# A change to a kernel

A Trainium2 kernel in raw Bass. Each change is traced through the code before it is run; then its result is given, and at the end why.

## The inputs

From the reference program:

~~~python
kernel_name = 'mk_gps_d1_gnn_r8_f77bd2'
~~~

The reference program's inputs, by name, type and shape:

~~~text
x: float32 [6250, 256]
src: int32 [106250]
dst: int32 [106250]
L0_gnn_W: float32 [8, 256, 32]
L0_gnn_bW: float32 [8, 32]
L0_gnn_a_src: float32 [8, 32]
L0_gnn_a_dst: float32 [8, 32]
L0_gnn_a_bias: float32 [8]
L0_mix_wq: float32 [256, 256]
L0_mix_wk: float32 [256, 256]
L0_mix_wv: float32 [256, 256]
L0_mix_wo: float32 [256, 256]
L0_mix_bo: float32 [256]
L0_mix_ln_k_g: float32 [64]
L0_mix_ln_k_b: float32 [64]
L0_mix_ln_v_g: float32 [64]
L0_mix_ln_v_b: float32 [64]
L0_ffn_Wg: float32 [256, 8]
L0_ffn_bg: float32 [8]
L0_ffn_W1: float32 [8, 256, 1024]
L0_ffn_b1: float32 [8, 1024]
L0_ffn_W2: float32 [8, 1024, 256]
L0_ffn_b2: float32 [8, 256]
~~~

## The kernel

This version passes the check below. Parts that the changes do not touch are left out, as marked.

~~~python
from contextlib import ExitStack
import concourse.bass as bass
from concourse import mybir
F32 = mybir.dt.float32
BF16 = mybir.dt.bfloat16
I32 = mybir.dt.int32
ALU = mybir.AluOpType
ACT = mybir.ActivationFunctionType
AX = mybir.AxisListType
MAXOP = bass.bass_isa.ReduceOp.max
P = 128
N = 6250
D = 256
KD = D // P
NT = 50
NP = NT * P
NPAIR = NT // 2
H, DH = 8, 32
ROW = D + H
WCOL = D + 2 * H
MH, MD = 4, 64
E_REAL = 2 * 50000 + N
EC = 832
EP = EC * P
HC = 32
NHIST = EC // (2 * HC)
WIN = 24
SG = 2
NG = WIN // SG
WSTEP, WLEN = 16, 40
NWROW = (EP - WLEN) // WSTEP + 1
WT = 10
NBUCK = 64
BT = 512 // NBUCK
NE, HID = 8, 1024
XROW = D + NE + 1
NOWHERE = 1 << 20
SPLIT = 9
FC = HID // P
TT = 256
XT = 58
TAIL = N - (N // P) * P
TAIL_T = N // P
EPS = 1e-5
ALPHA = 0.2
LOW, LOWER = -1e29, -1e30
assert NPAIR * 2 == NT and E_REAL <= EP and EC == NHIST * 2 * HC and TAIL_T == NT - 2
class Chain:
    def __init__(self, eng, sem):
        self.eng, self.sem, self.base, self.n = eng, sem, 0, 0
    def step(self, ins):
        self.n += 1
        ins.then_inc(self.sem, 1)
    def wait(self, upto=None):
        self.eng.wait_ge(self.sem, self.base + (self.n if upto is None else upto))
    def link(self, ins):
        self.step(ins)
        self.wait()
    def at(self, base):
        self.base, self.n = base, 0
def gps_layer(nc, x, src, dst, dst_next, gW, gbW, gas, gad, gab, wkvT, wq, woT, bo, lng, lnb, lncol,
              Wg, bg, W1, b1, W2, b2, out):
    ctx = ExitStack()
    def sb(name, shape, dt=F32):
        return ctx.enter_context(nc.sbuf_tensor(name, shape, dt))
    def sem(name):
        return ctx.enter_context(nc.semaphore(name))
    def dram(name, shape, dt=F32):
        return nc.dram_tensor(name, shape, dt, kind="Internal").ap()
    with ctx:
# ... lines 71 to 74 left out
        s2_tab = dram("s2_tab", (NP, H))
# ... lines 76 to 82 left out
        gath = sb("gath", [P, 2, WIN, ROW])
# ... lines 84 to 102 left out
        bg_b = sb("bg_b", [P, NE])
        ordn = sb("ordn", [P, NT, 4], I32)
        deg = sb("deg", [P, NT])
        rowp = sb("rowp", [P, NT])
        small = sb("small", [P, 4, NT])
        ranki = sb("ranki", [P, NT], I32)
        mxrem = sb("mxrem", [P, NT])
        winr = sb("winr", [P, NT], I32)
# ... lines 111 to 115 left out
        gmask = sb("gmask", [P, NT])
        gcumf = sb("gcumf", [P, 2, NPAIR])
        gbase = sb("gbase", [P, 2, NPAIR], I32)
        slots = sb("slots", [P, NT], I32)
        scumf = sb("scumf", [P, 2, NPAIR])
        scum = sb("scum", [P, 2, NPAIR], I32)
        nextra = sb("nextra", [P, 1], I32)
        vare = sb("vare", [P, 2])
        idx = sb("idx", [P, NT + 2, WIN], I32)
        idx_x = sb("idx_x", [P, NT + 2, WIN], I32)
        idxs = sb("idxs", [P, 2, WIN], I32)
        basei = sb("basei", [P, 2], I32)
        s2st = sb("s2st", [P, 2, H])
        rankst = sb("rankst", [P, 2], I32)
        fallf = sb("fallf", [P, 2])
        falls = sb("falls", [P, 1], I32)
        meta = sb("meta", [P, 2, NE + 1])
        metao = sb("metao", [P, 2, NE + 1])
        m_all = sb("m_all", [P, NT, H])
        den_all = sb("den_all", [P, NT, H])
        s2_all = sb("s2_all", [P, NT, H])
        stats = sb("stats", [P, 2, 6])
        mv = sb("mv", [P, 2, 2])
        rs = sb("rs", [P, 2, 2])
        kvr = sb("kvr", [P, 2, 2, 8])
        ez = sb("ez", [P, WIN, H])
# ... lines 142 to 151 left out
        def carve(area, spans):
            at, parts = spans["start"], []
            for n in spans["sizes"]:
                parts.append(area[:, at:at + n])
                at += n
            assert at <= area.shape[1], at
            return parts
# ... lines 159 to 173 left out
        xn, xTs, whs, kvs, kvq = carve(g, dict(start=4000, sizes=[2 * D, 2 * D, 2 * WCOL, 4 * D, 4 * D]))
        xn = xn.rearrange("p (b d) -> p b d", b=2)
        xTs = xTs.rearrange("p (k n) -> p k n", k=KD)
        whs = whs.rearrange("p (b c) -> p b c", b=2)
# ... lines 178 to 205 left out
        w1s, w2s, b1s, b2s, xs_s, xTe, hT = carve(
            g, dict(start=0, sizes=[2 * KD * HID, 2 * FC * D, 2 * FC, 2 * D, 2 * XROW, 2 * KD * TT, FC * TT]))
        w1s = w1s.rearrange("p (s k f) -> p s k f", s=2, k=KD)
        w2s = w2s.rearrange("p (s c n) -> p s c n", s=2, c=FC)
        b1s = b1s.rearrange("p (s c) -> p s c", s=2)
        b2s = b2s.rearrange("p (s n) -> p s n", s=2)
        xs_s = xs_s.rearrange("p (a d) -> p a d", a=2)
        xTe = xTe.rearrange("p (b k n) -> p b k n", b=2, k=KD)
        hT = hT.rearrange("p (c n) -> p c n", c=FC)
        ysb = shared[:, 0:2 * D].rearrange("p (a d) -> p a d", a=2)
        bank = [ctx.enter_context(nc.psum_tensor(f"bank{i}", [P, 512], F32)) for i in range(8)]
        S = {}
        for name in """consts pool_step dve_step dve_end passed act_step weights_in edges_in
            order_seen order_red order_known sort_in next_in sort_step sort_free sort_key sort_ps cur_in sort_placed sort_sent sorted
            hist_oh hist_used deg_ready rowp_ps ohd_ready cnt_ps cnt_used rank_ready ord_stored ord_in win_done
            mx_ready mx_done whs_free bases_free var_ready rstd_ready xn_ready tp_ready xT_ready wh_ps wh_ready
            s2_ready s2_sent s2_free s2_in kv_ps sq_ready kvar_ready krs_ready kn_ready kv_done kvd_ready t1_ps t1_ready
            mix_ps mix_ready mw_in mxs_ready base_ps base_copied base_ready tables_ready lwin_ready lwin_in idx_step
            x_ready x_win_in x_idx_ready x_pass x_done l_ready basei_ready g_blank slots_filled
            y_step lg_done lg_copied v2_ready r2_ready xn2_ready xn2_copied tp2_ready xTr_ready lg_ps x1_sent
            m01_ready pre_ps gap_ready gexp_ready slot_ready bounds_ready xs_blank xs_done xs_in xte_ps xte_ready
            h_ps h_ready y_ps y_ready ys_done ys_free""".split():
            S[name] = sem(name)
        for pass_ in ("x", "l"):
            for name in "f_in ex_in f_ready ex_ready accf_ready acc_ps unit".split():
                S[pass_, name] = sem(f"{pass_}_{name}")
            for name in "idxs_ready gath_in prod".split():
                S[pass_, name] = [sem(f"{pass_}_{name}_a"), sem(f"{pass_}_{name}_b")]
        for name in """wh_stored base_stored baseg_in ew_in ew_used""".split():
            S[name] = [sem(name + "_a"), sem(name + "_b")]
        def apart(eng):
            eng.sem_inc(S["passed"], 1)
        block = ctx.enter_context(nc.Block())
        NLOAD = 16
        unit_bound = NPAIR * (EP // WIN)
        @block.sync
        def _(sp):
            sp.dma_start(bcol, dst.rearrange("(p j) -> p j", j=EC)).then_inc(S["edges_in"], 16)
            sp.dma_start(dnext, dst_next.rearrange("(p j) -> p j", j=EC)).then_inc(S["edges_in"], 16)
            w = lambda o, i: sp.dma_start(o, i).then_inc(S["weights_in"], 16)
            w(wcat[:, :, 0:D], gW.rearrange("(k p) c -> p k c", p=P))
            w(avec[:, 0, :], gas.partition_broadcast(P))
# ... lines 248 to 262 left out
            sp.dma_start(wo_s, woT.rearrange("(k p) c -> p k c", p=P)).then_inc(S["mw_in"], 16)
            sp.wait_ge(S["consts"], 1)
            for i in range(XT // 2):
                sp.dma_start(xs_tab[i * 2 * TT:(i + 1) * 2 * TT, :].rearrange("(a p) c -> p a c", p=P),
# ... lines 267 to 269 left out
            with sp.If(unsorted > 0):
                sp.dma_start(srcc, src.rearrange("(p j) -> p j", j=EC)).then_inc(S["sort_in"], 16)
                sp.dma_start(dstc, dst.rearrange("(p j) -> p j", j=EC)).then_inc(S["sort_in"], 16)
                sp.dma_start(next_tab[0:NP, :].rearrange("(t p) c -> p t c", p=P), ordn[:, :, :]).then_inc(S["next_in"], 16)
                sp.dma_start(next_tab[NP:NP + 1, :], winr[0:1, 0:4]).then_inc(S["next_in"], 16)
                sp.wait_ge(S["win_done"], 16)
                sp.wait_ge(S["sorted"], 1)
                sp.dma_start(win_tab, bass.AP(src_tab.tensor, 0, [[WSTEP, NWROW], [1, WLEN]])).then_inc(S["win_done"], 16)
            sp.wait_ge(S["ord_stored"], 16 * NT)
            sp.dma_start(ordn[:, :, :], ord_tab.rearrange("(t p) c -> p t c", p=P)).then_inc(S["ord_in"], 16)
            sp.sem_inc(S["whs_free"], 1)
            with sp.Fori(0, NPAIR) as i:
                sp.wait_ge(S["wh_ready"], i + 1)
                for b in range(2):
                    sp.dma_start(wh_tab[bass.ds(i * (2 * P) + b * P, P), :], whs[:, b, 0:ROW]).then_inc(S["wh_stored"][b], 16)
                for b in range(2):
                    sp.wait_ge(S["wh_stored"][b], i * 16 + 16)
                sp.sem_inc(S["whs_free"], 1)
            sp.wait_ge(S["s2_sent"], 16 * NT)
            sp.dma_start(s2_all[:, :, :], s2_tab.rearrange("(t p) h -> p t h", p=P)).then_inc(S["s2_in"], 16)
            sp.sem_inc(S["bases_free"], 1)
            with sp.Fori(0, NPAIR) as i:
                sp.wait_ge(S["base_ready"], i + 1)
                for b in range(2):
                    sp.dma_start(base_tab[bass.ds(i * (2 * P) + b * P, P), :], base_s[:, b, :]).then_inc(S["base_stored"][b], 16)
                for b in range(2):
                    sp.wait_ge(S["base_stored"][b], i * 16 + 16)
                sp.sem_inc(S["bases_free"], 1)
            sp.wait_ge(S["bounds_ready"], 1)
            sp.wait_ge(S["slots_filled"], 1)
            ntile = sp.value_load(ebnd[0:1, 1, NE - 1:NE], min_val=1, max_val=XT - 1)
            sp.dma_start(xs_s, xs_tab[0:TT, :].rearrange("(a p) c -> p a c", p=P)).then_inc(S["xs_in"], 16)
# ... lines 302 to 305 left out
        def _(pool):
            def gather(o, table, index):
                return pool.indirect_dma_start(out=o, out_offset=None, in_=table,
                                               in_offset=bass.IndirectOffsetOnAxis(ap=index, axis=0))
            def scatter(table, index, i, **more):
                return pool.indirect_dma_start(out=table, out_offset=bass.IndirectOffsetOnAxis(ap=index, axis=0),
                                               in_=i, in_offset=None, **more)
            pc = Chain(pool, S["pool_step"])
            pc.step(pool.memset(ident[:, :], 0.0))
            pc.step(pool.memset(ltf[:, :], 1.0))
# ... lines 316 to 319 left out
            pc.step(pool.memset(blank[:, XROW - 1:XROW].bitcast(I32), NOWHERE))
            pc.step(pool.iota(iota_i[:, :], pattern=[[1, P]], base=0, channel_multiplier=0))
            pc.link(pool.iota(node_i[:, :], pattern=[[P, NT]], base=0, channel_multiplier=1))
            pc.step(pool.affine_select(out=ident[:, :], in_=ident[:, :], compare_op=ALU.not_equal, fill=1.0,
                                       base=0, pattern=[[-1, P]], channel_multiplier=1))
            pc.step(pool.affine_select(out=ltf[:, :], in_=ltf[:, :], compare_op=ALU.is_gt, fill=0.0,
                                       base=0, pattern=[[1, P]], channel_multiplier=-1))
            pc.link(pool.tensor_copy(iota_f[:, :], iota_i[:, :]))
            pool.tensor_copy(ltb[:, :], ltf[:, :]).then_inc(S["consts"], 1)
            pool.wait_ge(S["order_seen"], 1)
            pool.partition_all_reduce(fallf[:, 1:2], fallf[:, 0:1], P, MAXOP).then_inc(S["order_red"], 1)
            pool.wait_ge(S["order_known"], 1)
            unsorted = pool.value_load(falls[0:1, 0:1], min_val=0, max_val=1)
            with pool.If(unsorted > 0):
                pool.wait_ge(S["next_in"], 32)
                pool.sem_inc(S["sort_free"], 1)
                with pool.Fori(0, EC) as j:
                    pool.wait_ge(S["sort_key"], j + 1)
                    apart(pool)
                    gather(cur, next_tab, key).then_inc(S["cur_in"], 16)
                    pool.wait_ge(S["sort_placed"], j + 1)
                    apart(pool)
                    scatter(next_tab, key, cur).then_inc(S["sort_sent"], 16)
                    scatter(src_tab, place, edge_src).then_inc(S["sort_sent"], 16)
                    pool.wait_ge(S["sort_sent"], j * 32 + 32)
                    pool.sem_inc(S["sort_free"], 1)
                pool.sem_inc(S["sorted"], 1)
            pool.wait_ge(S["rank_ready"], 1)
            for t in range(NT):
                scatter(ord_tab, ranki[:, t:t + 1], ordn[:, t, :]).then_inc(S["ord_stored"], 16)
            def first_phase(i):
                pool.wait_ge(S["s2_ready"], i + 1)
                apart(pool)
                for b in range(2):
                    scatter(s2_tab, rankst[:, b:b + 1], s2st[:, b, :]).then_inc(S["s2_sent"], 16)
                pool.wait_ge(S["s2_sent"], i * 32 + 32)
                pool.sem_inc(S["s2_free"], 1)
            pool.sem_inc(S["s2_free"], 1)
            with pool.Fori(0, SPLIT) as i:
                first_phase(i)
            pool.wait_ge(S["mx_ready"], 1)
            pool.partition_all_reduce(mxrem[:, :], deg[:, :], P, MAXOP).then_inc(S["mx_done"], 1)
            with pool.Fori(SPLIT, NPAIR) as i:
                first_phase(i)
            for b in range(2):
                pool.wait_ge(S["wh_stored"][b], 16 * NPAIR)
            def rows(p, i, b):
                n = pool.value_load(slots[0:1, bass.ds(i * 2 + b, 1)], min_val=1, max_val=WIN)
                for k in range(WIN):
                    with pool.If(n > k):
                        gather(gath[:, b, k, :], wh_tab, idxs[:, b, k:k + 1]).then_inc(S[p, "gath_in"][b], 16)
            pool.wait_ge(S["tables_ready"], 1)
            pool.wait_ge(S["kv_done"], NPAIR + 2)
            pool.wait_ge(S["kn_ready"], NT)
            pool.memset(g, 0.0).then_inc(S["g_blank"], 1)
            pool.wait_ge(S["g_blank"], 1)
            with pool.If(unsorted > 0):
                pool.wait_ge(S["win_done"], 32)
                apart(pool)
            pool.wait_ge(S["win_done"], 16)
            pool.wait_ge(S["lwin_ready"], 1)
            for t in range(NT):
                gather(wina[:, t, :], win_tab, winr[:, t:t + 1]).then_inc(S["lwin_in"], 16)
            nx = pool.value_load(nextra[0:1, 0:1], min_val=0, max_val=EP // WIN)
            with pool.If(nx > 0):
                with pool.Fori(0, nx) as w:
                    pool.wait_ge(S["x_ready"], w + 1)
                    apart(pool)
                    lo = pool.value_load(ctl[0:1, 0:1], min_val=0, max_val=unit_bound)
                    npr = pool.value_load(ctl[0:1, 3:4], min_val=1, max_val=NPAIR)
                    ngr = pool.value_load(ctl[0:1, 2:3], min_val=1, max_val=NT // WT)
                    for gr in range(NT // WT):
                        with pool.If(ngr > gr):
                            for t in range(gr * WT, (gr + 1) * WT):
                                gather(wina[:, t, :], win_tab, winr[:, t:t + 1]).then_inc(S["x_win_in"], 16)
                    pool.wait_ge(S["x_idx_ready"], w + 1)
                    apart(pool)
                    with pool.Fori(0, npr) as i:
                        for b in range(2):
                            pool.wait_ge(S["x", "idxs_ready"][b], i + lo + 1)
                            rows("x", i, b)
                    pool.wait_ge(S["x_done"], w + 1)
                    apart(pool)
            pool.wait_ge(S["l_ready"], 1)
            for b in range(2):
                pool.wait_ge(S["base_stored"][b], 16 * NPAIR)
            with pool.Fori(0, NPAIR) as i:
# ... lines 407 to 409 left out
                pool.wait_ge(S["basei_ready"], i + 1)
                apart(pool)
                for b in range(2):
                    gather(baseg[:, b, :], base_tab, basei[:, b:b + 1]).then_inc(S["baseg_in"][b], 16)
            def x1_out(lo, hi):
                for t in range(lo, hi):
                    scatter(out, ordn[:, t, 0:1], x_all[:, t, :], bounds_check=N - 1, oob_is_err=False).then_inc(S["x1_sent"], 16)
            pool.wait_ge(S["lg_done"], 1)
            x1_out(0, NT // 3)
# ... lines 419 to 439 left out
        def _(act):
            def root(o, i, ready):
                nc.scalar.activation(o, i, ACT.Sqrt).then_inc(ready, 1)
            act.wait_ge(S["var_ready"], 1)
            root(rs[:, :, 1], rs[:, :, 0], S["rstd_ready"])
            def evacuate(i, first=False):
                act.wait_ge(S["tp_ready"], i + 1)
                if not first:
                    act.wait_ge(S["kv_ps"], i * 2)
                pair = bank[5][:, :].rearrange("p (k n) -> p k n", k=KD)
                nc.scalar.copy(xTs, pair).then_inc(S["xT_ready"], 1)
                nc.scalar.copy(xT_all[:, :, bass.ds(i * (2 * P), 2 * P)], pair).then_inc(S["xT_ready"], 1)
            def spreads(i, more=True):
                for b in range(2):
                    act.wait_ge(S["kv_ps"], i * 2 + (b + 1))
                    nc.scalar.activation(kvq[:, b, :], bank[2 + b][:, :], ACT.Square).then_inc(S["sq_ready"], 1)
                if more:
                    act.wait_ge(S["var_ready"], i + 2)
                    root(rs[:, :, 1], rs[:, :, 0], S["rstd_ready"])
                act.wait_ge(S["kvar_ready"], i + 1)
                root(kvr[:, 1, :, :], kvr[:, 0, :, :], S["krs_ready"])
            evacuate(0, True)
# ... lines 462 to 470 left out
            def exponentials(p, u, b):
                act.wait_ge(S[p, "f_in"], u * 2 + (b + 1))
                nc.scalar.activation(es[:, 3, :], es[:, 2, :], ACT.Exp).then_inc(S[p, "f_ready"], 1)
                act.wait_ge(S[p, "ex_in"], u * 2 + (b + 1))
                nc.scalar.activation(ez[:, :, :], ez[:, :, :], ACT.Exp).then_inc(S[p, "ex_ready"], 1)
# ... lines 476 to 490 left out
            def x1_root(i):
                act.wait_ge(S["v2_ready"], i + 1)
                root(rs[:, :, 1], rs[:, :, 0], S["r2_ready"])
            def x1_out(i):
                act.wait_ge(S["xn2_ready"], i + 1)
                nc.scalar.copy(xrow_all[:, bass.ds(i * 2, 2), 0:D], xn2s).then_inc(S["xn2_copied"], 1)
                act.wait_ge(S["tp2_ready"], i + 1)
                nc.scalar.copy(xTr, bank[5][:, :].rearrange("p (k n) -> p k n", k=KD)).then_inc(S["xTr_ready"], 1)
                act.wait_ge(S["xn2_copied"], i + 1)
                act.wait_ge(S["lg_ps"], i + 1)
                nc.scalar.copy(logit[:, bass.ds(i * 2, 2), :], bank[6][:, 0:2 * NE].rearrange("p (b e) -> p b e", b=2)
                               ).then_inc(S["lg_copied"], 1)
# ... lines 503 to 513 left out
            def weights(e, s):
                ew = lambda o, i: act.dma_start(o, i).then_inc(S["ew_in"][s], 16)
                ew(w1s[:, s, :, :], W1[bass.ds(e * D, D), :].rearrange("(k p) f -> p k f", p=P))
                ew(w2s[:, s, :, :], W2[bass.ds(e * HID, HID), :].rearrange("(c p) n -> p c n", p=P))
                ew(b1s[:, s, :], b1[bass.ds(e * P, P), :])
                ew(b2s[:, s, :], b2[bass.ds(e, 1), :].to_broadcast([P, D]))
# ... lines 520 to 523 left out
            def expert(ep, s):
                lo = act.value_load(ebnd[0:1, 0, bass.ds(ep * 2 + s, 1)], min_val=0, max_val=XT - 2)
                hi = act.value_load(ebnd[0:1, 1, bass.ds(ep * 2 + s, 1)], min_val=1, max_val=XT - 1)
                act.wait_ge(S["ew_in"][s], ep * 64 + 64)
                with act.Fori(lo, hi) as i:
                    for c in range(FC):
                        act.wait_ge(S["h_ps"], i * FC + (c + 1))
                        nc.scalar.activation(hT[:, c, :], bank[c % 4][:, 0:TT], ACT.Gelu,
                                             bias=b1s[:, s, c:c + 1]).then_inc(S["h_ready"], 1)
# ... lines 533 to 540 left out
        def _(v):
# ... lines 542 to 544 left out
            def inner_sum(o, i):
                return reduce(o, i, AX.X, ALU.add)
            v.wait_ge(S["edges_in"], 32)
            ch.link(tt(dfall, bcol, dnext, ALU.is_gt))
            ch.link(reduce(fallf[:, 0:1], dfall, AX.X, ALU.max))
            v.sem_inc(S["order_seen"], 1)
            v.wait_ge(S["consts"], 1)
            ch.link(ts(acol, bcol, 7, None, ALU.arith_shift_right))
            ch.link(ts(bcol, bcol, P - 1, None, ALU.bitwise_and))
# ... lines 554 to 630 left out
            v.sem_inc(S["rank_ready"], 1)
            v.wait_ge(S["weights_in"], 16 * NLOAD)
            for s in range(2):
                tmp = kvq[:, :, s * D:(s + 1) * D]
# ... lines 635 to 647 left out
            def x_rows(i):
                return lambda b: x_all[:, bass.ds(i * 2 + b, 1), :].rearrange("p o d -> p (o d)")
            def first_phase(i, now=True, ahead=True):
                if ahead:
                    for b in range(2):
                        ch.step(nc.vector.bn_stats(stats[:, b, :], x_rows(i + 1)(b)))
                    stats_in = ch.n
                if now:
                    v.wait_ge(S["wh_ps"], i + 1)
                    v.wait_ge(S["whs_free"], i + 1)
                    for b in range(2):
                        ch.step(tt(whs[:, b, :], bank[b][:, 0:WCOL], bias1, ALU.add))
                    wh_out = ch.n
                if ahead:
                    ch.wait(stats_in)
                    apart(v)
                    for b in range(2):
                        ch.step(nc.vector.bn_aggr(mv[:, b, :], stats[:, b, :]))
                    aggregated = ch.n
                if now:
                    for b in range(2):
                        v.wait_ge(S["sq_ready"], i * 2 + (b + 1))
                        ch.step(inner_sum(kvr[:, 0, b, :], kvq[:, b, :].rearrange("p (h d) -> p h d", d=MD)))
                    summed = ch.n
                if ahead:
                    ch.wait(aggregated)
                    ch.step(ts(vare[:, :], mv[:, :, 1], EPS, None, ALU.add))
                    var_in = ch.n
                if now:
                    ch.wait(wh_out)
                    v.sem_inc(S["wh_ready"], 1)
                    v.wait_ge(S["s2_free"], i + 1)
                    ch.step(copy(s2st[:, :, :], whs[:, :, ROW:WCOL]))
                    copy(rankst[:, :], ranki[:, bass.ds(i * 2, 2)]).then_inc(S["s2_ready"], 1)
                    ch.wait(summed)
                    ch.step(ts(kvr[:, 0, :, :], kvr[:, 0, :, :], 1.0 / MD, EPS, ALU.mult, ALU.add))
                    kvar_in = ch.n
                if ahead:
                    ch.wait(var_in)
                    nc.vector.reciprocal(rs[:, :, 0], vare[:, :]).then_inc(S["var_ready"], 1)
                if now:
                    ch.wait(kvar_in)
                    nc.vector.reciprocal(kvr[:, 0, :, :], kvr[:, 0, :, :]).then_inc(S["kvar_ready"], 1)
                if ahead:
                    v.wait_ge(S["rstd_ready"], i + 2)
                    if now:
                        v.wait_ge(S["tp_ready"], i + 1)
                    for b in range(2):
                        last = ts(xn[:, b, :], x_rows(i + 1)(b), mv[:, b, 0:1], rs[:, b, 1:2], ALU.subtract, ALU.mult)
                    last.then_inc(S["xn_ready"], 1)
                if now:
                    v.wait_ge(S["krs_ready"], i + 1)
                    v.wait_ge(S["kv_done"], i + 1)
                    for b in range(2):
                        tt(kvs[:, b, :].rearrange("p (h d) -> p h d", d=MD), bank[2 + b][:, :].rearrange("p (h d) -> p h d", d=MD),
                           kvr[:, 1, b, :].unsqueeze(2).to_broadcast([P, 8, MD]), ALU.mult).then_inc(S["kn_ready"], 1)
            first_phase(-1, now=False)
            start, per = ch.base + ch.n, 11
            with v.Fori(0, SPLIT) as i:
                ch.at(i * per + start)
                first_phase(i)
                assert ch.n == per, ch.n
            ch.at(start + SPLIT * per)
            v.wait_ge(S["ord_in"], 16)
            ch.step(copy(rowp[:, :], ordn[:, :, 1]))
            ch.step(copy(deg[:, :], ordn[:, :, 2]))
            ch.step(ts(valid[:, :], ordn[:, :, 0], float(N), None, ALU.is_lt))
            ch.step(nc.vector.memset(m_all[:, :, :], LOW))
            ch.step(nc.vector.memset(den_all[:, :, :], 0.0))
            ch.step(nc.vector.memset(ctlf[:, :], 0.0))
            ch.wait()
            v.sem_inc(S["mx_ready"], 1)
            def windows(c):
                c.link(copy(starti[:, :], rowp[:, :]))
                c.step(ts(winr[:, :], starti[:, :], WSTEP.bit_length() - 1, None, ALU.arith_shift_right))
                for n in range(4):
                    c.step(ts(bits[:, n, :], starti[:, :], n, 1, ALU.arith_shift_right, ALU.bitwise_and))
                c.wait()
                c.link(ts(winr[:, :], winr[:, :], NWROW - 1, None, ALU.min))
            def shifted(c, lo, n_tiles, o):
                tiles = slice(lo, lo + n_tiles)
                cur, other, width = wina, winb, WLEN
                for n in (3, 2, 1, 0):
                    width -= 1 << n
                    to = other[:, tiles, 0:width] if n else o[:, tiles, 0:WIN]
                    take = width if n else WIN
                    c.link(copy(to, cur[:, tiles, 0:take]))
                    apart(v)
                    c.link(nc.vector.copy_predicated(to, bits[:, n, tiles].unsqueeze(2).to_broadcast([P, n_tiles, take]),
                                                     cur[:, tiles, (1 << n):(1 << n) + take]))
                    cur, other = other, cur
                apart(v)
            def slot_groups(c):
                c.link(ts(small[:, 2, :], mxrem[:, :], 1.0, float(WIN), ALU.max, ALU.min))
                c.step(copy(slots[:, :], small[:, 2, :]))
                c.link(ts(small[:, 0, :], small[:, 2, :], float(SG - 1), None, ALU.add))
                c.link(copy(groups[:, :], small[:, 0, :]))
                c.link(ts(groups[:, :], groups[:, :], SG.bit_length() - 1, None, ALU.arith_shift_right))
            def running_sums(c, of_groups, of_slots):
                by_buffer = lambda a: a.rearrange("p (i b) -> p b i", b=2)
                for b in range(2):
                    for sums, at, of in ((gcumf, 5, of_groups), (scumf, 7, of_slots)):
                        c.step(scan(sums[:, b, :], onesf[:, 0:NPAIR], by_buffer(of)[:, b, :], ctlf[:, at + b:at + b + 1], ALU.mult, ALU.add))
                c.wait()
                c.step(copy(ctlf[:, 5:7], gcumf[:, :, NPAIR - 1]))
                c.step(copy(ctlf[:, 7:9], scumf[:, :, NPAIR - 1]))
                c.step(copy(scum[:, :, :], scumf[:, :, :]))
                c.step(tt(gbase[:, :, :], gcumf[:, :, :], by_buffer(groups[:, :]), ALU.subtract))
            windows(ch)
            v.sem_inc(S["lwin_ready"], 1)
            v.wait_ge(S["mx_done"], 1)
            ch.link(reduce(ctlf[:, 3:4], mxrem[:, :], AX.X, ALU.max))
            ch.link(ts(ctlf[:, 3:4], ctlf[:, 3:4], (WIN - 1) / 2 - WIN, 1.0 / WIN, ALU.add, ALU.mult))
            ch.link(ts(ctlf[:, 3:4], ctlf[:, 3:4], 0.0, None, ALU.max))
            ch.link(copy(nextra[:, :], ctlf[:, 3:4]))
            start = ch.base + ch.n
            with v.Fori(SPLIT, NPAIR - 1) as i:
                ch.at(i * per + (start - SPLIT * per))
                first_phase(i)
            ch.at(start + (NPAIR - 1 - SPLIT) * per)
            first_phase(NPAIR - 1, ahead=False)
            v.wait_ge(S["s2_in"], 16)
            ch.wait()
            v.sem_inc(S["tables_ready"], 1)
            v.wait_ge(S["mw_in"], 32)
            v.wait_ge(S["kv_done"], NPAIR + 2)
            per_head = lambda a: a.unsqueeze(1).to_broadcast([P, MH, MD])
            kv, aside = [base_s[:, i, :].rearrange("p (h d) -> p h d", h=MH) for i in range(2)]
            ch.step(nc.vector.memset(kvd, 0.0))
            ch.step(copy(ksum[:, :], bank[7][:, 0:2]))
            ch.link(tt(kv, bank[4][:, 0:D].rearrange("p (h d) -> p h d", h=MH), per_head(lngb[:, 0, 1, :]), ALU.mult))
            for j in range(2):
                ch.step(ts(aside[:, 2 * j:2 * j + 2, :], lngb[:, 1, 1, :].unsqueeze(1).to_broadcast([P, 2, MD]), ksum[:, j:j + 1], None, ALU.mult))
            ch.wait()
# ... lines 782 to 792 left out
            ch.wait()
            v.sem_inc(S["kvd_ready"], 1)
            v.wait_ge(S["t1_ps"], 1)
            ch.link(copy(t1, bank[6][:, :].rearrange("p (k c) -> p k c", k=2)))
            v.sem_inc(S["t1_ready"], 1)
            v.wait_ge(S["mix_ps"], 1)
            ch.link(copy(mixw[:, :, :], bank[7][:, :].rearrange("p (k c) -> p k c", k=2)))
            v.sem_inc(S["mix_ready"], 1)
            start, per = ch.base + ch.n, 5
            with v.Fori(0, NPAIR) as i:
                ch.at(i * per + start)
                v.wait_ge(S["base_ps"], i + 2)
                for b in range(2):
                    ch.step(tt(t1[:, b, :], bank[b][:, 0:D], bo_b[:, :], ALU.add))
                ch.wait()
                v.sem_inc(S["base_copied"], 1)
                v.wait_ge(S["bases_free"], i + 1)
                for b in range(2):
                    ch.step(tt(base_s[:, b, :], t1[:, b, :], x_rows(i)(b), ALU.add))
                ch.wait()
                v.sem_inc(S["base_ready"], 1)
                ch.step(copy(x_all[:, bass.ds(i * 2, 2), :], zeros[:, :].unsqueeze(1).to_broadcast([P, 2, D])))
                assert ch.n == per, ch.n
            ch.at(start + NPAIR * per)
            v.wait_ge(S["lwin_in"], 16 * NT)
            shifted(ch, 0, NT, idx)
            UNIT = 14
            def stage(p, i, b, index):
                copy(idxs[:, b, :], index[:, bass.ds(i * 2 + b, 1), :].rearrange("p o k -> p (o k)")
                     ).then_inc(S[p, "idxs_ready"][b], 1)
            def attend(p, cu, i, u, b, meanwhile=None):
                cu.at(u * (2 * UNIT) + b * UNIT)
                t = i * 2 + b
                one = lambda a: a[:, bass.ds(t, 1), :].rearrange("p o h -> p (o h)")
                ngath = v.value_load(scum[0:1, b, bass.ds(i, 1)], min_val=1, max_val=NT * EP)
                v.wait_ge(S[p, "gath_in"][b], ngath * 16)
                cu.step(ts(pen[:, :], iota_f[:, 0:WIN], deg[:, bass.ds(t, 1)], LOWER, ALU.is_ge, ALU.mult))
                cu.link(tt(ez[:, :, :], gath[:, b, :, D:ROW], s2_all[:, bass.ds(t, 1), :].to_broadcast([P, WIN, H]), ALU.add))
                cu.link(nc.vector.scalar_tensor_tensor(ez[:, :, :], ez[:, :, :], ALPHA, ez[:, :, :], ALU.mult, ALU.max))
                cu.link(tt(ez[:, :, :], ez[:, :, :], pen[:, :].unsqueeze(2).to_broadcast([P, WIN, H]), ALU.add))
# ... lines 833 to 862 left out
            def next_stage(p, i, b, n, index):
                if isinstance(i, int):
                    stage(p, i + 1, b, index)
                else:
                    with v.If(i < n - 1):
                        stage(p, i + 1, b, index)
            cx, ci, cu = Chain(v, S["x_pass"]), Chain(v, S["idx_step"]), Chain(v, S["x", "unit"])
            PASS, IDX = 38, 8
# ... lines 871 to 935 left out
            def nodes(i):
                copy(basei[:, :], ordn[:, bass.ds(i * 2, 2), 0]).then_inc(S["basei_ready"], 1)
            def x1_rows(i):
                ce.at(i * per)
# ... lines 940 to 961 left out
            def x1_norm(i):
                ce.at(i * per + (per - 2))
                v.wait_ge(S["r2_ready"], i + 1)
                v.wait_ge(S["lg_copied"], i + 1)
                for b in range(2):
                    ce.step(ts(xn2s[:, b, :], x_rows(i)(b), mv[:, b, 0:1], rs[:, b, 1:2], ALU.subtract, ALU.mult))
                ce.wait()
                v.sem_inc(S["xn2_ready"], 1)
                assert ce.n == 2, ce.n
            def l_pair(i, first=False):
                def between_a():
                    x1_rows(i - 1)
                    nodes(i)
                attend("l", cl, i, i, 0, None if first else between_a)
                next_stage("l", i, 0, NPAIR, idx)
                attend("l", cl, i, i, 1, None if first else lambda: x1_norm(i - 1))
                next_stage("l", i, 1, NPAIR, idx)
# ... lines 979 to 1059 left out
            def tokens_in(i, par):
                v.wait_ge(S["xs_in"], i * 16 + 16)
                copy(meta[:, :, :], xs_s[:, :, D:XROW])
                v.wait_ge(S["xte_ps"], i + 1)
                copy(xTe[:, bass.ds(par, 1), :, :].rearrange("p o k n -> p (o k) n"),
                     bank[6][:, :].rearrange("p (k n) -> p k n", k=KD)).then_inc(S["xte_ready"], 1)
# ... lines 1066 to 1089 left out
        def _(pe):
            mm = nc.tensor.matmul
            pe.wait_ge(S["consts"], 1)
            zb = zeros[:, :].bitcast(BF16)[:, 0:NT]
            mm(bank[0][:, 0:NT], onesb[:, :], zb, start=True, stop=False)
# ... lines 1095 to 1123 left out
            pe.sem_inc(S["kv_done"], 1)
            def kv_outer(i, rows=(P, P)):
                for b in range(2):
                    if rows[b]:
                        pe.wait_ge(S["kn_ready"], i * 2 + (b + 1))
                        for j in range(2):
                            keys = kvs[0:rows[b], b, j * P:(j + 1) * P]
                            mm(bank[4][:, j * P:(j + 1) * P], keys, kvs[0:rows[b], b, D + j * P:D + (j + 1) * P], start=False, stop=False)
                            mm(bank[7][:, j:j + 1], keys, onesf[0:rows[b], 0:1], start=False, stop=False)
                        last = mm(bank[6][:, 0:D], onesf[0:rows[b], :], kvs[0:rows[b], b, D:2 * D], start=False, stop=False)
                last.then_inc(S["kv_done"], 1)
            def first_phase(i, first=False):
                pe.wait_ge(S["xn_ready"], i + 1)
                if not first:
                    pe.wait_ge(S["xT_ready"], i * 2)
                for k in range(KD):
                    for b in range(2):
                        last = nc.tensor.transpose(bank[5][:, k * 2 * P + b * P:k * 2 * P + (b + 1) * P],
                                                   xn[:, b, k * P:(k + 1) * P], ident[:, :])
                last.then_inc(S["tp_ready"], 1)
                pe.wait_ge(S["xT_ready"], i * 2 + 1)
                if not first:
                    pe.wait_ge(S["wh_ready"], i)
                for b in range(2):
                    for k in range(KD):
                        last = mm(bank[b][:, 0:WCOL], xTs[:, k, b * P:(b + 1) * P], wcat[:, k, :], start=(k == 0), stop=(k == KD - 1))
                last.then_inc(S["wh_ps"], 1)
                if not first:
                    pe.wait_ge(S["kn_ready"], i * 2)
                for b in range(2):
                    for k in range(KD):
                        last = mm(bank[2 + b][:, :], xTs[:, k, b * P:(b + 1) * P], wkv[:, k, :], start=(k == 0), stop=(k == KD - 1))
                    last.then_inc(S["kv_ps"], 1)
            first_phase(0, True)
            with pe.Fori(1, NPAIR) as i:
# ... lines 1159 to 1161 left out
            for at in (bank[4][:, 0:D], bank[7][:, 0:2], bank[6][:, 0:D]):
                last = mm(at, ident[:, :], zeros[:, 0:at.shape[1]], start=False, stop=True)
            last.then_inc(S["kv_done"], 1)
            pe.wait_ge(S["mw_in"], 32)
            pe.wait_ge(S["kvd_ready"], 1)
            for j in range(2):
                last = mm(bank[6][:, j * D:(j + 1) * D], kvd[:, j, :], wq_s[:, j, :], start=True, stop=True)
            last.then_inc(S["t1_ps"], 1)
            pe.wait_ge(S["t1_ready"], 1)
            for k in range(KD):
                for j in range(2):
# ... lines 1173 to 1176 left out
            def mixed(i, first=False):
                pe.wait_ge(S["mxs_ready"], i + 1)
                if not first:
                    pe.wait_ge(S["base_copied"], i)
                for b in range(2):
                    for k in range(KD):
                        last = mm(bank[b][:, 0:D], mxs[:, k, b * P:(b + 1) * P], mixw[:, k, :], start=(k == 0), stop=(k == KD - 1))
                last.then_inc(S["base_ps"], 1)
# ... lines 1185 to 1187 left out
            def slot_sums(p, i, u, b):
                ng = pe.value_load(groups[0:1, bass.ds(i * 2 + b, 1)], min_val=1, max_val=NG)
                nprod = pe.value_load(gbase[0:1, b, bass.ds(i, 1)], min_val=0, max_val=NT * EP)
                pe.wait_ge(S[p, "accf_ready"], u * 2 + (b + 1))
                mm(bank[b][:, 0:D], ident[:, :], accf[:, :], start=True, stop=False)
                for q in range(NG):
                    with pe.If(ng > q):
                        pe.wait_ge(S[p, "prod"][b], nprod + (q + 1))
                        for k in range(q * SG, (q + 1) * SG):
                            mm(bank[b][:, 0:D], ident[:, :], gath[:, b, k, 0:D], start=False, stop=False)
                mm(bank[b][:, 0:D], ident[:, :], zeros[:, :], start=False, stop=True).then_inc(S[p, "acc_ps"], 1)
# ... lines 1199 to 1212 left out
            def gate(i):
                pe.wait_ge(S["xn2_ready"], i + 1)
                for k in range(KD):
                    for b in range(2):
                        last = nc.tensor.transpose(bank[5][:, k * 2 * P + b * P:k * 2 * P + (b + 1) * P],
                                                   xn2s[:, b, k * P:(k + 1) * P], ident[:, :])
                last.then_inc(S["tp2_ready"], 1)
                pe.wait_ge(S["xTr_ready"], i + 1)
                for b in range(2):
                    for k in range(KD):
                        last = mm(bank[6][:, b * NE:(b + 1) * NE], xTr[:, k, b * P:(b + 1) * P], wg_s[:, k, :], start=(k == 0), stop=(k == KD - 1))
                last.then_inc(S["lg_ps"], 1)
# ... lines 1225 to 1234 left out
            def tokens_in(i, first=False):
                pe.wait_ge(S["xs_in"], i * 16 + 16)
                if not first:
                    pe.wait_ge(S["xte_ready"], i)
                for k in range(KD):
                    for a in range(2):
                        last = nc.tensor.transpose(bank[6][:, k * TT + a * P:k * TT + (a + 1) * P],
                                                   xs_s[:, a, k * P:(k + 1) * P], ident[:, :])
                last.then_inc(S["xte_ps"], 1)
# ... lines 1244 to 1251 left out
                    def up(i, c):
                        pe.wait_ge(S["h_ready"], i * FC + (c + 1))
                        for k in range(KD):
                            last = mm(bank[c % 4][:, 0:TT], w1s[:, s, k, c * P:(c + 1) * P],
                                      xTe[:, bass.ds(i % 2, 1), k, :].rearrange("p o n -> p (o n)"), start=(k == 0), stop=(k == KD - 1))
                        last.then_inc(S["h_ps"], 1)
                    def down(i, c):
                        pe.wait_ge(S["h_ready"], i * FC + (c + 5))
                        for a in range(2):
                            last = mm(bank[4 + a][:, 0:D], hT[:, c, a * P:(a + 1) * P], w2s[:, s, c, :], start=(c == 0), stop=(c == FC - 1))
                        if c == FC - 1:
                            last.then_inc(S["y_ps"], 1)
# ... lines 1264 to 1275 left out
def kernel(x, src, dst, L0_gnn_W, L0_gnn_bW, L0_gnn_a_src, L0_gnn_a_dst, L0_gnn_a_bias, L0_mix_wq, L0_mix_wk, L0_mix_wv,
# ... lines 1277 to 1283 left out
    arrays = {
# ... lines 1285 to 1299 left out
        "lncol": a(np.tile(np.stack([np.asarray(L0_mix_ln_k_g), np.asarray(L0_mix_ln_k_b)], axis=1), (P // MD, 1))),
# ... lines 1301 to 1308 left out
    args = [nc.dram_tensor(f"in_{n}", v.shape, mybir.dt.from_np(v.dtype), kind="ExternalInput").ap() for n, v in arrays.items()]
    out = nc.dram_tensor("out", (N, D), F32, kind="ExternalOutput").ap()
# ... lines 1311 to 1314 left out
~~~

## The check

Each version is built for the chip and then run in the instruction-level simulator with its race detector on. The run must end, and the outputs must be finite and agree with the reference within bounds. A version can fail by a data race, a semaphore race, a deadlock, NaN or inf, wrong values, a read of memory that it has not written, or a refusal by the build. The simulator fills memory that was never written with NaN and refuses most reads of bytes that still belong to an earlier tile.

## Change 1, to the kernel above

~~~diff
--- before.py
+++ after.py
@@ -125,8 +125,6 @@
         idx_x = sb("idx_x", [P, NT + 2, WIN], I32)
         idxs = sb("idxs", [P, 2, WIN], I32)
         basei = sb("basei", [P, 2], I32)
-        s2st = sb("s2st", [P, 2, H])
-        rankst = sb("rankst", [P, 2], I32)
         fallf = sb("fallf", [P, 2])
         falls = sb("falls", [P, 1], I32)
         meta = sb("meta", [P, 2, NE + 1])
@@ -215,11 +213,11 @@
         ysb = shared[:, 0:2 * D].rearrange("p (a d) -> p a d", a=2)
         bank = [ctx.enter_context(nc.psum_tensor(f"bank{i}", [P, 512], F32)) for i in range(8)]
         S = {}
-        for name in """consts pool_step dve_step dve_end passed act_step weights_in edges_in
+        for name in """consts pool_step dve_step dve_end passed weights_in edges_in
             order_seen order_red order_known sort_in next_in sort_step sort_free sort_key sort_ps cur_in sort_placed sort_sent sorted
             hist_oh hist_used deg_ready rowp_ps ohd_ready cnt_ps cnt_used rank_ready ord_stored ord_in win_done
             mx_ready mx_done whs_free bases_free var_ready rstd_ready xn_ready tp_ready xT_ready wh_ps wh_ready
-            s2_ready s2_sent s2_free s2_in kv_ps sq_ready kvar_ready krs_ready kn_ready kv_done kvd_ready t1_ps t1_ready
+            s2_in kv_ps sq_ready kvar_ready krs_ready kn_ready kv_done kvd_ready t1_ps t1_ready
             mix_ps mix_ready mw_in mxs_ready base_ps base_copied base_ready tables_ready lwin_ready lwin_in idx_step
             x_ready x_win_in x_idx_ready x_pass x_done l_ready basei_ready g_blank slots_filled
             y_step lg_done lg_copied v2_ready r2_ready xn2_ready xn2_copied tp2_ready xTr_ready lg_ps x1_sent
@@ -282,11 +280,10 @@
                 sp.wait_ge(S["wh_ready"], i + 1)
                 for b in range(2):
                     sp.dma_start(wh_tab[bass.ds(i * (2 * P) + b * P, P), :], whs[:, b, 0:ROW]).then_inc(S["wh_stored"][b], 16)
-                for b in range(2):
-                    sp.wait_ge(S["wh_stored"][b], i * 16 + 16)
+                    sp.dma_start(s2_tab[bass.ds(i * (2 * P) + b * P, P), :], whs[:, b, ROW:WCOL]).then_inc(S["wh_stored"][b], 16)
+                for b in range(2):
+                    sp.wait_ge(S["wh_stored"][b], i * 32 + 32)
                 sp.sem_inc(S["whs_free"], 1)
-            sp.wait_ge(S["s2_sent"], 16 * NT)
-            sp.dma_start(s2_all[:, :, :], s2_tab.rearrange("(t p) h -> p t h", p=P)).then_inc(S["s2_in"], 16)
             sp.sem_inc(S["bases_free"], 1)
             with sp.Fori(0, NPAIR) as i:
                 sp.wait_ge(S["base_ready"], i + 1)
@@ -347,22 +344,8 @@
             pool.wait_ge(S["rank_ready"], 1)
             for t in range(NT):
                 scatter(ord_tab, ranki[:, t:t + 1], ordn[:, t, :]).then_inc(S["ord_stored"], 16)
-            def first_phase(i):
-                pool.wait_ge(S["s2_ready"], i + 1)
-                apart(pool)
-                for b in range(2):
-                    scatter(s2_tab, rankst[:, b:b + 1], s2st[:, b, :]).then_inc(S["s2_sent"], 16)
-                pool.wait_ge(S["s2_sent"], i * 32 + 32)
-                pool.sem_inc(S["s2_free"], 1)
-            pool.sem_inc(S["s2_free"], 1)
-            with pool.Fori(0, SPLIT) as i:
-                first_phase(i)
             pool.wait_ge(S["mx_ready"], 1)
             pool.partition_all_reduce(mxrem[:, :], deg[:, :], P, MAXOP).then_inc(S["mx_done"], 1)
-            with pool.Fori(SPLIT, NPAIR) as i:
-                first_phase(i)
-            for b in range(2):
-                pool.wait_ge(S["wh_stored"][b], 16 * NPAIR)
             def rows(p, i, b):
                 n = pool.value_load(slots[0:1, bass.ds(i * 2 + b, 1)], min_val=1, max_val=WIN)
                 for k in range(WIN):
@@ -380,6 +363,10 @@
             pool.wait_ge(S["lwin_ready"], 1)
             for t in range(NT):
                 gather(wina[:, t, :], win_tab, winr[:, t:t + 1]).then_inc(S["lwin_in"], 16)
+            for b in range(2):
+                pool.wait_ge(S["wh_stored"][b], 32 * NPAIR)
+            for t in range(NT):
+                gather(s2_all[:, t, :], s2_tab, ordn[:, t, 0:1]).then_inc(S["s2_in"], 16)
             nx = pool.value_load(nextra[0:1, 0:1], min_val=0, max_val=EP // WIN)
             with pool.If(nx > 0):
                 with pool.Fori(0, nx) as w:
@@ -676,9 +663,6 @@
                 if now:
                     ch.wait(wh_out)
                     v.sem_inc(S["wh_ready"], 1)
-                    v.wait_ge(S["s2_free"], i + 1)
-                    ch.step(copy(s2st[:, :, :], whs[:, :, ROW:WCOL]))
-                    copy(rankst[:, :], ranki[:, bass.ds(i * 2, 2)]).then_inc(S["s2_ready"], 1)
                     ch.wait(summed)
                     ch.step(ts(kvr[:, 0, :, :], kvr[:, 0, :, :], 1.0 / MD, EPS, ALU.mult, ALU.add))
                     kvar_in = ch.n
@@ -702,7 +686,7 @@
                         tt(kvs[:, b, :].rearrange("p (h d) -> p h d", d=MD), bank[2 + b][:, :].rearrange("p (h d) -> p h d", d=MD),
                            kvr[:, 1, b, :].unsqueeze(2).to_broadcast([P, 8, MD]), ALU.mult).then_inc(S["kn_ready"], 1)
             first_phase(-1, now=False)
-            start, per = ch.base + ch.n, 11
+            start, per = ch.base + ch.n, 10
             with v.Fori(0, SPLIT) as i:
                 ch.at(i * per + start)
                 first_phase(i)
@@ -766,7 +750,6 @@
                 first_phase(i)
             ch.at(start + (NPAIR - 1 - SPLIT) * per)
             first_phase(NPAIR - 1, ahead=False)
-            v.wait_ge(S["s2_in"], 16)
             ch.wait()
             v.sem_inc(S["tables_ready"], 1)
             v.wait_ge(S["mw_in"], 32)
@@ -815,6 +798,7 @@
                 assert ch.n == per, ch.n
             ch.at(start + NPAIR * per)
             v.wait_ge(S["lwin_in"], 16 * NT)
+            v.wait_ge(S["s2_in"], 16 * NT)
             shifted(ch, 0, NT, idx)
             UNIT = 14
             def stage(p, i, b, index):
~~~

### Trace

1. The hunks, in order.
 - Allocations: `s2st` ([P,2,8] F32) and `rankst` ([P,2] I32) go.
 - Semaphores: `act_step`, `s2_ready`, `s2_sent` and `s2_free` go.
 - SP first loop: each b now issues two stores, `whs[:, b, 0:ROW]` to `wh_tab` and `whs[:, b, ROW:WCOL]` to `s2_tab`, both on `S["wh_stored"][b]`; the waits become `i * 32 + 32`. The SP load of `s2_all` goes, with its `s2_sent` wait.
 - Pool: the s2 scatter loops go, and so does the `wh_stored` wait at `16 * NPAIR` ahead of `tables_ready`.
 - Pool, after the `wina` gathers: a wait for `32 * NPAIR` and 50 gathers of `s2_tab` into `s2_all`.
 - DVE `first_phase`: the `s2_free` wait and two copies go; `per` is 10.
 - DVE: the `s2_in` wait at 16 leaves the place before `tables_ready`; a wait at `16 * NT` comes before `shifted`.

2. Names. No printed line still uses `s2st`, `rankst`, `s2_ready`, `s2_sent` or `s2_free`. No printed line uses `act_step` either, though parts of the ACT block are left out. SBUF shrinks by 64 + 8 bytes per partition, so space is not in question.

3. Does `per = 10` match? With both flags on, the steps are 2 `bn_stats`, 2 adds into `whs`, 2 `bn_aggr`, 2 `inner_sum`, 1 for `vare` and 1 for `kvr`: 10. The old eleventh was the `s2st` copy. The second loop uses `start - SPLIT * per`, so at i=9 its base is `start`. The last call without `ahead` contributes 2+2+1=5, and nothing there assumes a fixed value. `ch.wait()` then uses the true count. This closes by the assertion `assert ch.n == per, ch.n`.

4. Does a shared semaphore for two stores confuse the waits? At i=0 SP waits for 32 on each b, at i=12 for 416, at i=24 for 800. Two DMAs at 16 each give exactly 32 per trip, and no later trip is issued before both waits are met. The Trainium skill (DMA: Bandwidth & Descriptors) warns that intermediate values of a shared semaphore prove nothing. Here only the full sum is waited for, and Pool's `32 * NPAIR` = 800 is also the full total. The count closes.

5. Is the new order of s2 right? Previously row `rank` of `s2_tab` received node s2, and the load was in rank order. Now row n holds node n, and `s2_all[:, t, :]` is fetched by `ordn[:, t, 0:1]`. That column is the node id, as `scatter(out, ordn[:, t, 0:1], ...)` and `nodes` use it. The table is `(NP, H)` and SP fills 25*256 = 6400 rows, which is all of it. `base_tab` is already gathered with the same ids through `basei`. The gather has 8 floats per partition on both sides and runs on Pool, where the skill puts indirect DMA. Values close, as far as the printed lines go.

6. Do the gathers see written bytes, and do readers wait? Pool waits 800 on both semaphores before the first one, so `s2_tab` has landed. `ordn` reached SBUF under `ord_in`, which DVE awaited before the `tables_ready` that Pool awaits. DVE now waits 16*50 = 800 on `s2_in` before `shifted`, and the calls of `attend` follow. `attend` is partly left out, but its printed read of `s2_all` lies there. No cycle arises: SP's stores need only `wh_ready`, which DVE raises without Pool.

7. What did the removed waits order besides the tables? `whs` is carved from `g` at start 4000: `xn` takes 512, `xTs` takes 512, so `whs` occupies columns 5024 to 5567. Pool then runs `pool.memset(g, 0.0).then_inc(S["g_blank"], 1)`. That writes the `g` from which `whs` is carved, so it overwrites `whs`. Before the change Pool had waited `wh_stored` to its total of `16 * NPAIR` before this memset. The new wait of 800 stands after the memset and after the `wina` gathers.

8. Is there another order between SP's last reads of `whs` and the memset? Pool's remaining waits right before it are `tables_ready` at 1, `kv_done` at `NPAIR + 2` = 27 and `kn_ready` at 50.
 - `tables_ready`: DVE reaches it after `first_phase(24)`. There it waited `whs_free` for 25. SP raises that once before the loop and once per finished trip, so 25 covers trips 0 to 23 only. For trip 24 DVE writes `whs`, raises `wh_ready` to 25 and does not wait for the store before `tables_ready`.
 - `kv_done` and `kn_ready` come from PE and DVE. PE waits `wh_ready`, which says the data was copied out of PSUM, not that DMA has read it. The printed PE waits up to the last `kv_done` contain no SP signal raised after trip 24.
 - The old second path, where SP passed the loop, loaded `s2_all`, raised `s2_in`, and DVE awaited it before `tables_ready`, is deleted too.

9. Could `bases_free` help? SP raises it after its loop, but DVE waits for it in the base loop, after `tables_ready`. Pool does not depend on that before the memset. Could `mw_in` help? Its loads are issued before SP's loop. Neither orders trip 24.

10. Concretely, after `wh_ready` = 25 SP issues four DMAs reading `whs`, columns 0:ROW and ROW:WCOL for b=0 and 1. Pool's memset can begin once `kvs` and the closing matmuls are finished. Issue order gives no protection, since SP and Pool are independent engines; the Trainium skill (The Big Picture) says unsynced concurrent access to the same memory is a real hazard. Whether the DMA usually wins on time does not matter for an order check. Trips 0 to 23 are protected by the `whs_free` chain into DVE and then `tables_ready`.

11. Weighing. The counts, the table order and the new s2 reads close. The unordered pair is the trip-24 DMA read of `whs` against Pool's `memset(g)`; it exists on every schedule because no wait links them. Wrong rows in `wh_tab` or `s2_tab` would follow only if the memset came early, so that ranks behind the race. The forecast is a data race on the `gath` area.

Verdict before the run: it fails with a data race (chance of passing: 5 in 100).

### Result

The version failed with a data race.

~~~text
RaceCondition: Single-core race (core 0)
WRITE(gath) without proper synchronization with prior op READ(gath) that updates wh_stored_a to 784, but this WRITE only waited on wh_stored_a >= 768. The prior op is SDMA packets on HWDGE queue of SP (qSPDynamicHW) engines 0,1,2,3,4,5,6,7,8,9,10,11,12,13,14,15 (#147 on engine 0).
Prior Instruction I-141 :  SP DMACopy out=[dt.float32@wh_tab_set:R[SP_tmp_139][[264, 128], [1, 264]], R64[SP_bcreg1_lo:SP_bcreg1_hi]] in=[dt.float32@gath_set+5024:[[12672, 128], [1, 264]], R64[SP_bcreg1_lo:SP_bcreg1_hi]] queue=qSPDynamicHW mode=Copy oob_is_err=True cce_op=AluOpType.bypass single_packet=False ant_dge_precooked=True  update:S[wh_stored_a]+=16
Current Instruction I-453 :  PL Memset wait:S[kn_ready]>=50 out=[dt.float32@gath_set:[[12672, 128], [1, 12672]]] mode=Const constant=0  update:S[g_blank]++1
~~~

## Trying a fix

Steps 7 and 8 found this fault. The read of `gath` at 5024 is trip 24's first b=0 store, raising `wh_stored_a` from 768 to 784; the WRITE is `pool.memset(g, 0.0)`, I-453. Pool's wait for `32 * NPAIR` must precede that memset, which also covers the `s2_tab` gathers.

~~~diff
--- before.py
+++ after.py
@@ -355,4 +355,6 @@
             pool.wait_ge(S["kv_done"], NPAIR + 2)
             pool.wait_ge(S["kn_ready"], NT)
+            for b in range(2):
+                pool.wait_ge(S["wh_stored"][b], 32 * NPAIR)
             pool.memset(g, 0.0).then_inc(S["g_blank"], 1)
             pool.wait_ge(S["g_blank"], 1)
@@ -364,6 +366,4 @@
             for t in range(NT):
                 gather(wina[:, t, :], win_tab, winr[:, t:t + 1]).then_inc(S["lwin_in"], 16)
-            for b in range(2):
-                pool.wait_ge(S["wh_stored"][b], 32 * NPAIR)
             for t in range(NT):
                 gather(s2_all[:, t, :], s2_tab, ordn[:, t, 0:1]).then_inc(S["s2_in"], 16)
~~~

At 800 on both `wh_stored` semaphores all 100 stores have finished reading `whs`, so the memset comes after them. The later `wh_tab` and `s2_tab` gathers follow in Pool order. No deadlock is seen: SP's stores need only `wh_ready`, which does not depend on the memset. The remaining risk is a second fault in the new `s2_all` gathers or a left-out reader that relied on the old `s2_in` wait. That risk looks small. Chance of passing: 88 in 100.

The patched version passed the check.

The run confirms that waiting for 800 before the memset removes the race and shows no second fault; the patched version was not run on a chip. It cures the fault: the memset and the `wina` gathers wait for trip 24's stores again, as they did before the change. "must precede" is too strong: DVE waiting `whs_free` at 26 before `tables_ready` would also serve. "need only `wh_ready`" is false: SP first waits for `ord_stored`.

## Why change 1 failed

The rule is the one that the message applies: a Pool compute write, such as this memset, must be ordered after the completion of every earlier DMA reading the same bytes. Before the change, Pool's own `16 * NPAIR` wait did this, and DVE's `s2_in` wait before `tables_ready` also followed SP's loop.

A chip is exposed too: The Big Picture calls unsynced access a real hazard, and late DMA reads could store zeros. Actual timing: not run.

The trace in hindsight. Steps 7 and 8 decided it, and they hold.

Step 6 is false in "SP's stores need only `wh_ready`", as the try was, and in "which DVE raises without Pool": DVE waits on Pool's `consts` at 1, and on `mx_done` at 1 before trips 9 to 24; `ord_in` also hangs on Pool's `ord_stored`. No cycle follows, because Pool raises all of these before it waits for `tables_ready`.

The other numbers recount correctly: 10 steps, 416 and 800, columns 5024 to 5567. That `g` lies in `gath`, and the claim about PE's waits, rested partly on left-out lines; the message bears out both. The ids and counts of steps 4 and 5 fit the patched version, which keeps those lines.

To carry over. When a change moves or deletes a wait on DMA stores, list every later compute write to the buffer those stores read, aliased carvings included, and check that each such write is still ordered, directly or through another engine, after the completion of every earlier DMA that reads those bytes, the last trip's included.
